# A change to a kernel

A Trainium2 kernel in raw Bass. Each change is traced through the code before it is run; then its result is given, and at the end why.

## The inputs

From the reference program:

~~~python
kernel_name = 'mk_prb_d2_jaxref_r8_069a81'
~~~

The reference program's inputs, by name, type and shape:

~~~text
L0_attn_x: float32 [1, 2048, 128]
L0_attn_Wq: float32 [128, 128]
L0_attn_Wk: float32 [128, 128]
L0_attn_Wv: float32 [128, 128]
L0_attn_Wo: float32 [128, 128]
L0_attn_bo: float32 [128]
L0_ffn_Wqkv: float32 [6, 128, 3072]
L0_ffn_q_scale: float32 [6, 64]
L0_ffn_k_scale: float32 [6, 64]
L0_ffn_Wo: float32 [6, 1024, 128]
L0_ffn_ln_g: float32 [6, 128]
L0_ffn_ln_b: float32 [6, 128]
L0_ffn_W1: float32 [6, 128, 682]
L0_ffn_b1: float32 [6, 682]
L0_ffn_W2: float32 [6, 341, 128]
L0_ffn_b2: float32 [6, 128]
L1_attn_theta_log: float32 [64]
L1_attn_nu_log: float32 [64]
L1_attn_gamma_log: float32 [64]
L1_attn_B_re: float32 [64, 128]
L1_attn_B_im: float32 [64, 128]
L1_attn_C_re: float32 [128, 64]
L1_attn_C_im: float32 [128, 64]
L1_attn_D: float32 [128]
L1_ffn_fast_b: float32 [16, 16]
L1_ffn_w_fc: float32 [512, 128]
L1_ffn_w_proj: float32 [128, 512]
L1_ffn_u: float32 [512, 16]
L1_ffn_v: float32 [16, 128]
L1_ffn_gate: float32 []
~~~

## The kernel

This version passes the check below. Parts that the changes do not touch are left out, as marked.

~~~python
from contextlib import ExitStack
import concourse.bass as bass
import numpy as np
from concourse import mybir
F32 = mybir.dt.float32
BF16 = mybir.dt.bfloat16
ALU = mybir.AluOpType
ACT = mybir.ActivationFunctionType
AX = mybir.AxisListType
P = 128
T = 2048
D = 128
# ... lines 13 to 19 left out
WIN = 32
INNER = HEADS * DH
FF = int(D * 4 * 2 / 3)
# ... lines 23 to 35 left out
def program(nc, a, out):
    ctx = ExitStack()
    with ctx:
# ... lines 39 to 47 left out
        ident = sb("ident", [P, P])
# ... lines 49 to 55 left out
        a_w = sb("a_w", [P, 4 * D])
# ... lines 57 to 60 left out
        l_b = sb("l_b", [P, D])
        l_ct = sb("l_ct", [P, D])
        l_fb = sb("l_fb", [16, 16])
        l_ut = sb("l_ut", [16, 512])
        l_v = sb("l_v", [16, D])
        loaded_a = sem("loaded_a")
        loaded_l = sem("loaded_l")
        w = dict(PS=PS, XT=XT, XN=XN, X0=X0, X1=X1, ident=ident, ident_bf=ident_bf, mean_w=mean_w, eps_c=eps_c,
                      loaded_x=loaded_x, loaded_const=loaded_const, const_ready=const_ready,
                      ident_ready=ident_ready, a_w=a_w, a_bo=a_bo, l_w=l_w, l_vec=l_vec, l_gate=l_gate, l_b=l_b,
# ... lines 71 to 75 left out
def stage_norm_input(nc, a, m):
    PS, XT, XN, X0, X1 = m["PS"], m["XT"], m["XN"], m["X0"], m["X1"]
    with ExitStack() as ctx:
# ... lines 79 to 82 left out
        xin = sb("xin", [P, NT, D])
# ... lines 84 to 96 left out
        def _(sp):
            sp.dma_start(m["ident"][:, :], a["c_ident"]).then_inc(m["loaded_const"], 16)
# ... lines 99 to 102 left out
            sp.dma_start(m["a_w"][:, :], a["a_w"]).then_inc(m["loaded_a"], 16)
# ... lines 104 to 109 left out
        def _(pool):
            pool.memset(m["mean_w"][:, :], 1.0 / D).then_inc(m["const_ready"], 1)
# ... lines 112 to 115 left out
        def _(pe):
            pe.wait_ge(m["loaded_const"], 16)
            pe.wait_ge(m["loaded_x"], 16 * NG)
            for n in range(NT):
                pe.transpose(PS[:, n // 4, (n % 4) * P:(n % 4 + 1) * P], xin[:, n, :], m["ident"][:, :])\
# ... lines 121 to 131 left out
        def _(act):
            for g in range(NG):
                act.wait_ge(turned, 4 * g + 4)
                act.activation(XT[:, g * GT:(g + 1) * GT], PS[:, g, :], ACT.Copy).then_inc(xt_ready, 1)
# ... lines 136 to 145 left out
        def _(dve):
            dve.wait_ge(m["loaded_const"], 16)
            dve.tensor_copy(m["ident_bf"][:, :], m["ident"][:, :]).then_inc(m["ident_ready"], 1)
# ... lines 149 to 154 left out
            for g in range(NG):
                cols = slice(g * GT, (g + 1) * GT)
                dve.tensor_tensor(XN[:, cols], XN[:, cols], sqr[:, cols], ALU.mult).then_inc(xn_ready, 1)
# ... lines 158 to 161 left out
def stage_mixed_attention(nc, a, m):
    PS, XT, XN = m["PS"], m["XT"], m["XN"]
    LH, E = 4, 8
    LW = LH * E
    GW = D - LW
    GH = GW // E
    BLK = 64
    PA = PS[:, 0, :]
    PB = PS[0:LW, 1, :]
    SCO = PS[:, 2:4, :].rearrange("p b n -> p (b n)").rearrange("p (h n) -> p h n", h=LH)
    PTB = PS[:, 4:6, :].rearrange("p b n -> p (b n)")
    QF = PS[0:GW, 6, 0:P]
    CT = PS[:, 6, P:2 * P]
    OG = PS[:, 6, 2 * P:2 * P + GW]
    OL = PS[:, 6, 2 * P + GW:2 * P + GW + LH * (E + 1)].rearrange("p (h e) -> p h e", h=LH)
    CX = PS[0:GW, 7, 0:GW + 1]
    with ExitStack() as ctx:
        def sb(name, shape, dt=F32):
            return ctx.enter_context(nc.sbuf_tensor(name, shape, dt))
        def sem(name):
            return ctx.enter_context(nc.semaphore(name))
        wq_z = sb("wq_z", [P, LH, LW])
        maskf = sb("a_maskf", [P, 2, 2 * P])
        mask = sb("a_mask", [P, 2, 2 * P], BF16)
        bmask = sb("a_bmask", [GW, GW])
        ones = sb("a_ones", [P, 1])
        xs = [sb(f"a_xs{i}", [P, P]) for i in range(2)]
        qk = [sb(f"a_qk{i}", [P, 2 * D]) for i in range(2)]
        kt = [sb(f"a_kt{i}", [LW, P]) for i in range(4)]
        qz = [sb(f"a_qz{i}", [LW, LH, P]) for i in range(2)]
        vx = [sb(f"a_vx{i}", [P, GW + 1]) for i in range(2)]
        vl = [sb(f"a_vl{i}", [P, LH, E + 1]) for i in range(4)]
        qm = [sb(f"a_qm{i}", [P, GH]) for i in range(2)]
        qd = [sb(f"a_qd{i}", [P, GW]) for i in range(2)]
        qe = [sb(f"a_qe{i}", [P, GW]) for i in range(2)]
        qs = [sb(f"a_qs{i}", [P, GH]) for i in range(2)]
        qi = [sb(f"a_qi{i}", [P, GH]) for i in range(2)]
        qf = [sb(f"a_qf{i}", [P, GW]) for i in range(2)]
        ke = [sb(f"a_ke{i}", [P, GW]) for i in range(2)]
        kp = [sb(f"a_kp{i}", [P, GW]) for i in range(2)]
        kf = [sb(f"a_kf{i}", [P, GW]) for i in range(2)]
        qft = [sb(f"a_qft{i}", [GW, P]) for i in range(2)]
        cx = sb("a_cx", [GW, GW + 1])
        cd = sb("a_cd", [GW, 1])
        cr = sb("a_cr", [GW, 1])
        cn = [sb(f"a_cn{i}", [GW, GW]) for i in range(2)]
        mx = sb("a_mx", [P, LH])
        sm = sb("a_sm", [P, LH, 2 * P])
        pr = [sb(f"a_pr{i}", [P, LH, 2 * P]) for i in range(2)]
        pt = sb("a_pt", [P, LH * 2 * P])
        oi = sb("a_oi", [P, LH])
        oc = [sb(f"a_oc{i}", [P, D]) for i in range(4)]
        oct_ = sb("a_oct", [P, P])
        loaded = sem("a_loaded")
        prepared = sem("a_prepared")
        zeroed = sem("a_zeroed")
        pe_sems = ("proj", "qft", "cx", "sc", "pt", "pv", "ct", "out")
        act_sems = ("qk", "kt", "qz", "vx", "vl", "ke", "qe", "qfe", "ex", "pte", "cte")
        dve_sems = ("qm", "qs", "qi", "kf", "cxa", "cda", "cra", "cn", "mx", "sm", "og", "oi", "ol", "xt")
        pool_sems = ("xs", "qd", "qf", "kp")
        sems = {f"{e}_{n}": sem(f"a_{e}_{n}") for e, ns in (
            ("pe", pe_sems), ("act", act_sems), ("dve", dve_sems), ("pool", pool_sems)) for n in ns}
        S = sems
        block = ctx.enter_context(nc.Block())
        TB = 4
        def n_(b, j):
            return b * TB + (CREDIT + j + 1)
        def n2(b, j, i):
            return b * (2 * TB) + (CREDIT + 2 * j + i + 1)
        def credit(eng, names):
            for n in names:
                eng.sem_inc(sems[n], CREDIT)
        def tiles(eng, slot):
            for k in range(TB):
                slot(0, k, lambda lag, k=k: k >= lag)
            with eng.Fori(1, NT // TB) as b:
                for k in range(TB):
                    slot(b, k, lambda lag: True)
            for k in range(3):
                slot(NT // TB, k, lambda lag, k=k: k < lag)
        @block.sync
        def _(sp):
            sp.dma_start(maskf[:, :, :], a["a_mask"]).then_inc(loaded, 16)
            sp.dma_start(bmask[:, :], a["a_bmask"]).then_inc(loaded, 16)
        @block.tensor
        def _(pe):
            def slot(b, k, on_):
                if on_(0):
                    pe.wait_ge(S["pool_xs"], n_(b, k))
                    pe.wait_ge(S["act_vl"], n_(b, k) - 1)
                    x = xs[k % 2][:, :]
                    pe.matmul(PA[:, 0:3 * D], x, m["a_w"][:, 0:3 * D], start=True, stop=True)
                    pe.matmul(PA[0:LW, 3 * D:4 * D], m["a_w"][:, D:D + LW], x, start=True, stop=True)
# ... lines 255 to 267 stand in the diff
                    pe.wait_ge(S["act_pte"], n_(b, j) - 1)
                    for h in range(LH):
                        for c in range(2):
# ... lines 271 to 323 stand in the diff
            pe.wait_ge(m["loaded_a"], 32)
            tiles(pe, slot)
# ... lines 326 to 344 stand in the diff
                    act.wait_ge(S["act_ke"], n - 2)
                    act.activation(qk[i][:, :], PA[:, 0:2 * D], ACT.Copy).then_inc(S["act_qk"], 1)
                    act.wait_ge(S["pe_sc"], n - 2)
                    act.activation(kt[k % 4][:, :], PA[0:LW, 3 * D:4 * D], ACT.Copy).then_inc(S["act_kt"], 1)
                    act.activation(qz[i][:, :, :].rearrange("p h n -> p (h n)"), PB, ACT.Copy)\
                       .then_inc(S["act_qz"], 1)
                    act.wait_ge(S["pe_cx"], n2(b, k - 2, 1))
                    act.activation(vx[i][:, 0:GW], PA[:, 2 * D + LW:3 * D], ACT.Copy).then_inc(S["act_vx"], 1)
                    act.wait_ge(S["pe_pv"], n - 3)
# ... lines 354 to 359 stand in the diff
                    act.wait_ge(S["pool_qd"], n)
                    act.wait_ge(S["pool_qf"], n - 2)
                    act.activation(qe[i][:, :], qd[i][:, :], ACT.Exp).then_inc(S["act_qe"], 1)
                if on_(1):
                    j = k - 1
                    act.wait_ge(S["dve_sm"], n_(b, j))
# ... lines 366 to 376 stand in the diff
        @block.vector
        def _(dve):
            def heads(x, n=GH):
                return x.rearrange("p (h e) -> p h e", h=n)
            def slot(b, k, on_):
                if on_(0):
                    n = n_(b, k)
                    i = k % 2
                    dve.wait_ge(S["act_qk"], n)
                    dve.wait_ge(S["pool_qd"], n - 2)
                    dve.tensor_reduce(qm[i][:, :], heads(qk[i][:, LW:D]), AX.X, ALU.max).then_inc(S["dve_qm"], 1)
                def context(j, i):
                    nb = n2(b, j, i)
                    dve.wait_ge(S["pe_cx"], nb)
                    dve.wait_ge(S["dve_cn"], nb - 1)
                    dve.tensor_tensor(cx[:, :], CX, cx[:, :], ALU.add).then_inc(S["dve_cxa"], 1)
                    dve.wait_ge(S["dve_cxa"], nb)
                    dve.tensor_scalar(cd[:, :], cx[:, GW:GW + 1], 1e-6, None, ALU.add).then_inc(S["dve_cda"], 1)
                    dve.wait_ge(S["dve_cda"], nb)
                    dve.reciprocal(cr[:, :], cd[:, :]).then_inc(S["dve_cra"], 1)
                    dve.wait_ge(S["dve_cra"], nb)
                    dve.scalar_tensor_tensor(out=cn[(i + 1) % 2][:, :], in0=cx[:, 0:GW], scalar=cr[:, 0:1],
                                             in1=bmask[:, :], op0=ALU.mult, op1=ALU.mult).then_inc(S["dve_cn"], 1)
                if on_(1):
                    j = k - 1
                    context(j, 0)
                    n = n_(b, j)
                    dve.wait_ge(S["pe_sc"], n)
                    dve.tensor_reduce(mx[:, :], SCO, AX.X, ALU.max).then_inc(S["dve_mx"], 1)
                    dve.wait_ge(S["dve_mx"], n)
# ... lines 407 to 413 stand in the diff
                    dve.wait_ge(S["act_qe"], n)
                    dve.tensor_reduce(qs[i][:, :], heads(qe[i][:, :]), AX.X, ALU.add).then_inc(S["dve_qs"], 1)
                    dve.wait_ge(S["dve_qs"], n)
                    dve.wait_ge(S["pool_qf"], n - 2)
                    dve.reciprocal(qi[i][:, :], qs[i][:, :]).then_inc(S["dve_qi"], 1)
                    dve.wait_ge(S["act_ke"], n)
                    dve.wait_ge(S["pool_kp"], n)
                    dve.wait_ge(S["pe_cx"], n2(b, k - 2, 1))
                    dve.scalar_tensor_tensor(out=kf[i][:, :], in0=ke[i][:, :], scalar=1.0, in1=kp[i][:, :],
                                             op0=ALU.min, op1=ALU.add).then_inc(S["dve_kf"], 1)
                if on_(3):
                    dve.wait_ge(S["pe_out"], n_(b, k - 3))
                if on_(2):
                    dve.wait_ge(S["pe_pv"], n_(b, k - 2))
                if on_(1):
                    j = k - 1
                    dve.wait_ge(S["pe_cx"], n2(b, j, 1))
                    dve.wait_ge(S["pe_ct"], n_(b, j) - 4)
                    dve.tensor_copy(oc[j % 4][:, LW:D], OG).then_inc(S["dve_og"], 1)
                if on_(2):
                    j = k - 2
                    n = n_(b, j)
                    dve.reciprocal(oi[:, :], OL[:, :, E]).then_inc(S["dve_oi"], 1)
                    dve.wait_ge(S["dve_oi"], n)
                    dve.tensor_tensor(heads(oc[j % 4][:, 0:LW], LH), OL[:, :, 0:E],
                                      oi[:, :].unsqueeze(2).to_broadcast([P, LH, E]), ALU.mult)\
                       .then_inc(S["dve_ol"], 1)
                if on_(3):
                    j = k - 3
# ... lines 443 to 448 stand in the diff
            dve.tensor_copy(mask[:, :, :], maskf[:, :, :]).then_inc(prepared, 1)
            dve.memset(cx[:, :], 0.0).then_inc(prepared, 1)
            dve.memset(cn[0][:, :], 0.0).then_inc(prepared, 1)
            dve.wait_ge(prepared, 3)
            dve.wait_ge(zeroed, 2)
            tiles(dve, slot)
        @block.gpsimd
        def _(pool):
# ... lines 457 to 484 stand in the diff
            pool.memset(kt[3][:, :], 0.0)
            for v in vx:
                pool.memset(v[:, :], 1.0)
            for v in vl:
                last = pool.memset(v[:, :, :], 1.0)
            last.then_inc(zeroed, 1)
            pool.wait_ge(zeroed, 1)
            pool.wait_ge(m["loaded_a"], 32)
            for h in range(LH):
                last = pool.tensor_copy(wq_z[:, h, h * E:(h + 1) * E], m["a_w"][:, h * E:(h + 1) * E])
            last.then_inc(zeroed, 1)
            pool.wait_ge(zeroed, 2)
            tiles(pool, slot)
def stage_layers(nc, a, m):
    PS, X0, X1 = m["PS"], m["X0"], m["X1"]
    QK = [PS[:, 0, :], PS[:, 1, :]]
    VB = PS[:, 2, :]
    TR = PS[:, 3, :]
    PO = PS[:, 4, :]
    SO = PS[:, 5:7, :]
    SC, OC, OE = 0, 2 * 2 * WIN, DH + 1
    AC = PS[:, 7, 0:P]
    with ExitStack() as ctx:
        def sb(name, shape, dt=F32):
            return ctx.enter_context(nc.sbuf_tensor(name, shape, dt))
        def sem(name):
            return ctx.enter_context(nc.semaphore(name))
        wqkv = sb("wqkv", [P, 3 * INNER])
        wo = sb("wo", [P, HEADS // 2, D])
        w1 = sb("w1", [P, 2 * FF])
        w2 = sb("w2", [P, len(FCH), D])
        par = sb("par", [P, NPAR])
        qks = sb("qks", [P, DEPTH, 4 * DH])
        xpos = sb("xpos", [P, 4 * DH])
        rot = sb("rot", [P, NT + 1, 2 * DH])
        kshift = sb("kshift", [P, 1])
        maskf = sb("maskf", [P, 2, P])
        mask = sb("mask", [P, 2, P], BF16)
        half_c = sb("half_c", [P, 8])
        ones = sb("ones", [P, 1])
        xs = [sb(f"xs{i}", [P, WIN + P]) for i in range(2)]
        lay4 = sb("lay4", [P, 4 * DH])
        tab = [sb(f"tab{i}", [P, 4, DH]) for i in range(2)]
        sq = [sb(f"sq{i}", [P, BANK]) for i in range(2)]
        ss = [sb(f"ss{i}", [P, 8]) for i in range(2)]
        sg = [sb(f"sg{i}", [P, 8]) for i in range(2)]
        rn = [sb(f"rn{i}", [P, 8]) for i in range(2)]
        qn = [sb(f"qn{i}", [P, BANK]) for i in range(2)]
        cm = [sb(f"cm{i}", [P, BANK]) for i in range(2)]
        rs = [sb(f"rs{i}", [P, BANK]) for i in range(2)]
        qr = [sb(f"qr{i}", [P, BANK]) for i in range(2)]
        qkt = [sb(f"qkt{i}", [P, 4, WIN + P]) for i in range(UT)]
        vs = [sb(f"vs{i}", [P, 4, 2, DH + 1]) for i in range(4)]
        mx = [sb(f"mx{i}", [P, 2, 2]) for i in range(2)]
        sm = [sb(f"sm{i}", [P, 2, 2, DH]) for i in range(2)]
        pr = [sb(f"pr{i}", [P, 2, P]) for i in range(2)]
        po = [sb(f"po{i}", [P, BANK]) for i in range(2)]
        ri = [sb(f"ri{i}", [P, 2, 2]) for i in range(2)]
        on = [sb(f"on{i}", [P, 2, 2, DH]) for i in range(2)]
        xc = sb("xc", [P, T])
        st = sb("st", [P, T])
        gl = [sb(f"gl{i}", [P, GT]) for i in range(2)]
        hb = [[sb(f"hb{i}_{c}", [P, GT]) for c in range(len(FCH))] for i in range(2)]
        loaded_tab, loaded_qkv, loaded_wo, loaded_mlp = (sem(n) for n in
                                                        ("loaded_tab", "loaded_qkv", "loaded_wo", "loaded_mlp"))
        ready = sem("ready")
        unit_sems = {n: sem("u_" + n) for n in (
            "qk_done", "v_done", "tr_done", "pv_done", "s_done", "wo_done", "po_done",
            "sq_ready", "v_ready", "qkt_ready", "po_ready", "p_ready",
            "ss_ready", "qn_ready", "cm_ready", "qr_ready", "ri_ready", "on_ready", "mx_ready", "sm_ready",
            "kp_ready", "sg_ready", "rn_ready", "rs_ready")}
        S = unit_sems
        x_staged, tab_ready, lay_ready, x1_ready = (sem(n) for n in ("x_staged", "tab_ready", "lay_ready", "x1_ready"))
        mean_done, centred, squared, var_done, logged, rstd_ready, scaled, xn_ready = (
            sem(n) for n in ("f_mean_done", "f_centred", "f_squared", "f_var_done", "f_logged", "f_rstd_ready",
                             "f_scaled", "f_xn_ready"))
        ha_done, hg_done, gl_ready, h_ready, mo_done, x0_ready = (
            sem(n) for n in ("ha_done", "hg_done", "gl_ready", "h_ready", "mo_done", "x0_ready"))
        block = ctx.enter_context(nc.Block())
        def n_unit(l, b, j):
# ... lines 565 to 610 left out
        def _(pe):
            def slot(l, b, k, on_):
# ... lines 613 to 619 left out
                if on_(5):
# ... lines 621 to 625 left out
                    for p in range(2):
                        last = pe.matmul(AC, wo[:, 2 * g + p, :], po[(k - 1) % 2][:, (2 + p) * P:(3 + p) * P],
                                         start=(g == 0 and p == 0), stop=(g == UT - 1 and p == 1))
                    last.then_inc(S["wo_done"], 1)
                def values(windows):
# ... lines 631 to 633 left out
                    for w in windows:
                        for h in range(2):
                            last = pe.matmul(VB[64 * h:64 * h + 64, w * P:(w + 1) * P],
                                             xs[par_][:, WIN * w:WIN * w + 2 * WIN], wv[:, h, :, :],
                                             start=True, stop=True)
                    return last
# ... lines 640 to 642 left out
                if on_(3) or on_(4):
                    pe.wait_ge(S["po_ready"], n_po(l, b, k) - 1)
                    last = None
                    if on_(3):
                        j = k - 3
                        pe.wait_ge(S["p_ready"], n_unit(l, b, j))
                        for p in range(2):
                            last = pe.transpose(PO[:, p * P:(p + 1) * P], pr[j % 2][:, p, :], m["ident"][:, :])
                    if on_(4):
                        j = k - 4
                        pe.wait_ge(S["on_ready"], n_unit(l, b, j))
                        for p in range(2):
                            last = pe.transpose(PO[:, (2 + p) * P:(3 + p) * P],
                                                on[j % 2][:, p, :, :].rearrange("p a b -> p (a b)"), m["ident"][:, :])
                    last.then_inc(S["po_done"], 1)
                if on_(2):
# ... lines 659 to 661 left out
                    for p in range(4):
                        last = pe.transpose(TR[:, p * P:(p + 1) * P], qr[j % 2][:, p * P:(p + 1) * P], m["ident"][:, :])
                    last.then_inc(S["tr_done"], 1)
# ... lines 665 to 681 left out
                if on_(3):
                    j = k - 3
                    for p in range(2):
                        for w in range(4):
                            for h in range(2):
                                rows = slice(64 * h, 64 * h + 64)
                                last = pe.matmul(SO[WIN * w:WIN * w + WIN, h, OC + p * OE:OC + (p + 1) * OE],
                                                 po[k % 2][rows, p * P + WIN * w:p * P + WIN * w + WIN],
                                                 vs[j % 4][rows, w, p, :], start=True, stop=True,
                                                 skip_group_check=True)
                    last.then_inc(S["pv_done"], 1)
# ... lines 693 to 696 left out
                if on_(2):
                    j = k - 2
                    g = j % UT
                    for p in range(2):
                        for w in range(4):
                            for h in range(2):
                                rows = slice(64 * h, 64 * h + 64)
                                last = pe.matmul(SO[WIN * w:WIN * w + WIN, h, SC + p * 64:SC + (p + 1) * 64],
                                                 qkt[g][rows, p, WIN + WIN * w:2 * WIN + WIN * w],
                                                 qkt[g][rows, 2 + p, WIN * w:WIN * w + 2 * WIN],
                                                 start=False, stop=True, skip_group_check=True)
                    last.then_inc(S["s_done"], 1)
            def mlp(l):
# ... lines 710 to 728 left out
                def outp(g):
# ... lines 730 to 732 left out
                    for c, (o, n) in enumerate(FCH):
                        last = pe.matmul(PS[:, 6 + g % 2, :], w2[0:n, c, :], hb[g % 2][c][0:n, :],
                                         start=(c == 0), stop=(c == len(FCH) - 1))
                    last.then_inc(mo_done, 1)
# ... lines 737 to 751 left out
        def _(act):
            def slot(l, b, k, on_):
# ... lines 754 to 764 left out
                if on_(3) or on_(4):
# ... lines 766 to 771 left out
                    act.activation(po[k % 2][:, lo:hi], PO[:, lo:hi], ACT.Copy).then_inc(S["po_ready"], 1)
                if on_(2):
# ... lines 774 to 776 left out
                    act.activation(qkt[j % UT][:, :, WIN:WIN + P], TR.rearrange("p (a b) -> p a b", a=4), ACT.Copy)\
                       .then_inc(S["qkt_ready"], 1)
                if on_(0):
                    act.wait_ge(S["v_done"], n_unit(l, b, k))
                    act.wait_ge(S["pv_done"], n_unit(l, b, k) - 4)
                    act.activation(vs[k % 4][:, :, :, 0:DH], VB.rearrange("p (w r e) -> p w r e", w=4, r=2),
                                   ACT.Copy).then_inc(S["v_ready"], 1)
# ... lines 784 to 807 left out
        def _(dve):
# ... lines 809 to 815 left out
            def heads(x):
                return x.rearrange("p (h e) -> p h e", e=DH)
            def slot(l, b, k, on_):
# ... lines 819 to 828 left out
                if on_(3):
# ... lines 830 to 832 left out
                    dve.tensor_tensor(sm[j % 2][:, :, :, :].rearrange("p r h e -> p h r e"), sc,
                                      mx[j % 2][:, :, :].unsqueeze(3).to_broadcast([P, 2, 2, DH]), ALU.subtract)\
                       .then_inc(S["sm_ready"], 1)
                if on_(4):
# ... lines 837 to 839 left out
                    dve.tensor_tensor(on[j % 2][:, :, :, :].rearrange("p r h e -> p h r e"), o[:, :, :, 0:DH],
                                      ri[j % 2][:, :, :].unsqueeze(3).to_broadcast([P, 2, 2, DH]), ALU.mult)\
# ... lines 842 to 850 left out
                if on_(1):
# ... lines 852 to 856 left out
                    dve.tensor_tensor(heads(qn[i][:, :]), heads(QK[i]),
                                      rn[i][:, :].unsqueeze(2).to_broadcast([P, 8, DH]), ALU.mult)\
# ... lines 859 to 862 left out
                    for s in range(2):
                        last = dve.tensor_tensor(
                            heads(cm[i][:, 256 * s:256 * s + 256]), heads(qn[i][:, 256 * s:256 * s + 256]),
                            tab[(j // UT) % 2][:, 2 * s, :].unsqueeze(1).to_broadcast([P, 4, DH]), ALU.mult)
                    last.then_inc(S["cm_ready"], 1)
                if on_(0):
                    n = n_unit(l, b, k)
                    dve.wait_ge(S["sq_ready"], n)
                    dve.tensor_reduce(ss[k % 2][:, :], heads(sq[k % 2][:, :]), AX.X, ALU.add)\
# ... lines 872 to 876 left out
                if on_(5) and k % UT == 0:
# ... lines 878 to 880 left out
                    for h in range(2):
                        r = slice(64 * h, 64 * h + 64)
                        dve.tensor_tensor(X1[r, bass.ds(t0 + h, P)], AC[r, :], X0[r, bass.ds(t0 + h, P)], ALU.add)\
                           .then_inc(x1_ready, 1)
            def mlp(l):
# ... lines 886 to 891 left out
                for g in range(NG):
                    cols = slice(g * GT, (g + 1) * GT)
                    dve.tensor_tensor(xc[:, cols], xc[:, cols], st[:, cols], ALU.mult).then_inc(scaled, 1)
                    dve.wait_ge(scaled, l * NG + (g + 1))
                    dve.tensor_scalar(xc[:, cols], xc[:, cols], par[:, 0:1], par[:, 1:2], ALU.mult, ALU.add)\
                       .then_inc(xn_ready, 1)
                for g in range(NG):
                    for c, (o, n) in enumerate(FCH):
# ... lines 900 to 904 left out
                        dve.scalar_tensor_tensor(out=hb[g % 2][c][0:n, :], in0=PS[0:n, 2 * c, :],
                                                 scalar=par[0:n, 3 + c:3 + c + 1], in1=gl[i % 2][0:n, :],
                                                 op0=ALU.add, op1=ALU.mult).then_inc(h_ready, 1)
# ... lines 908 to 910 left out
            def residual(l, g):
                dve.wait_ge(mo_done, l * NG + (g + 1))
                for h in range(2):
                    r = slice(64 * h, 64 * h + 64)
# ... lines 915 to 923 left out
        def _(pool):
# ... lines 925 to 928 left out
            for q in qkt:
                last = pool.memset(q[:, :, :], 0.0)
            last.then_inc(lay_ready, 1)
            pool.wait_ge(lay_ready, 1)
            pool.wait_ge(ready, 3)
            def stage(l, b, t):
                if not (isinstance(b, int) and b == 0 and t < 2):
                    pool.wait_ge(S["v_done"], n_unit(l, b, (t - 1) * UT - 1))
                pool.tensor_tensor(xs[t % 2][:, :], X0[:, bass.ds(b * (2 * P) + t * P, WIN + P)],
                                   ones[:, 0:1].to_broadcast([P, WIN + P]), ALU.mult).then_inc(x_staged, 1)
            def table(l, b, t):
                if not (isinstance(b, int) and b == 0 and t < 2):
                    pool.wait_ge(S["cm_ready"], n_unit(l, b, (t - 1) * UT - 1))
                pool.tensor_tensor(
                    tab[t % 2][:, :, :].rearrange("p (s c) e -> p s (c e)", s=2),
                    lay4[:, :].rearrange("p (s n) -> p s n", s=2),
                    rot[:, bass.ds(b * 2 + t, 1), :].to_broadcast([P, 2, 2 * DH]), ALU.mult).then_inc(tab_ready, 1)
            def slot(l, b, k, on_):
                if on_(1):
# ... lines 948 to 953 left out
                    for s in range(2):
                        for h in range(2):
# ... lines 956 to 958 left out
                            last = pool.tensor_tensor(
                                part(rs[i], h), part(qn[i], 1 - h),
                                tab[(j // UT) % 2][:, 2 * s + 1, 32 * h:32 * h + 32].unsqueeze(1)
                                .to_broadcast([P, 4, 32]), ALU.mult)
                    last.then_inc(S["rs_ready"], 1)
                if on_(0):
# ... lines 965 to 969 left out
                    pool.tensor_tensor(qkt[g][:, 2:4, 0:WIN], qkt[g][:, 2:4, P:P + WIN],
                                       kshift[:, 0:1].unsqueeze(2).to_broadcast([P, 2, WIN]), ALU.mult)\
# ... lines 972 to 979 left out
            with pool.Fori(0, DEPTH) as l:
                pool.wait_ge(x0_ready, l * (2 * NG) + CREDIT)
                pool.tensor_tensor(lay4[:, :], xpos[:, :], qks[:, bass.ds(l, 1), :].rearrange("p o n -> p (o n)"),
                                   ALU.mult).then_inc(lay_ready, 1)
# ... lines 984 to 987 left out
def stage_last_layer(nc, a, m, out):
# ... lines 989 to 991 left out
    FC = FH // P
# ... lines 993 to 998 left out
    with ExitStack() as ctx:
# ... lines 1000 to 1004 left out
        hs = sb("l_hs", [P, T])
# ... lines 1006 to 1021 left out
        bs = sb("l_bs", [P, D])
        bt = sb("l_bt", [P, D])
        cs = sb("l_cs", [P, D])
# ... lines 1025 to 1028 left out
        yo = sb("l_yo", [P, NT, D])
# ... lines 1030 to 1058 left out
        def _(pe):
# ... lines 1060 to 1069 left out
            pe.transpose(PS[:, 0, 0:P], bs[:, :], m["ident"][:, :]).then_inc(bt_done, 1)
# ... lines 1071 to 1076 left out
            for c in range(2 * FC):
                last = pe.transpose(PS[:, 2 + c // 4, (c % 4) * P:(c % 4 + 1) * P], wfin[:, c, :], m["ident"][:, :])
            last.then_inc(wt_done, 1)
# ... lines 1080 to 1095 left out
            for n, (s, g) in enumerate(scan):
# ... lines 1097 to 1105 left out
                pe.matmul(PS[:, n % 4, 0:(g + 1) * GT - lo], la[:, s, 0:P],
                          hs[:, lo - (1 << s):(g + 1) * GT - (1 << s)], start=True, stop=True).then_inc(sh_done, 1)
# ... lines 1108 to 1111 left out
            for g in range(NG):
                cols = slice(g * GT, (g + 1) * GT)
                pe.matmul(PS[:, g, :], cs[:, :], hs[:, cols], start=True, stop=False)
                pe.wait_ge(rr_ready, FC * (g + 1))
                for c in range(FC):
                    last = pe.matmul(PS[:, g, :], wtt[:, FC + c, :], rr[:, c, cols], start=False, stop=(c == FC - 1))
                last.then_inc(y_done, 1)
            for g in range(NG):
                pe.wait_ge(yt_ready, g + 1)
                for n in range(4 * g, 4 * g + 4):
                    last = pe.transpose(PS[:, 4 + g, (n % 4) * P:(n % 4 + 1) * P], yt[:, n * P:(n + 1) * P],
                                        m["ident"][:, :])
                last.then_inc(back_done, 1)
        @block.scalar
        def _(act):
# ... lines 1127 to 1138 left out
            act.activation(bt[:, :], PS[:, 0, 0:P], ACT.Copy).then_inc(a_step, 1)
            for s in range(STEPS - 1):
                act.wait_ge(pow_done, s + 1)
                act.activation(la[:, s + 1, :], PS[:, 1, 0:2 * P], ACT.Copy).then_inc(pow_ready, 1)
# ... lines 1143 to 1149 left out
            act.activation(wtt[:, :, :].rearrange("p c n -> p (c n)"), flat(PS[:, 2:4, :]), ACT.Copy)\
               .then_inc(wt_ready, 1)
            act.wait_ge(t1_done, 1)
            act.activation(t1[:, :], PS[0:16, 0, :], ACT.Copy, scale=m["l_gate"][0:16, 0:1]).then_inc(t1_ready, 1)
            for g in range(NG):
                act.wait_ge(bu_done, g + 1)
                act.activation(hs[:, g * GT:(g + 1) * GT], PS[:, 4 + g, :], ACT.Copy).then_inc(bu_ready, 1)
# ... lines 1157 to 1160 left out
            for g in range(NG):
                act.wait_ge(back_done, g + 1)
                act.activation(yo[:, 4 * g:4 * g + 4, :].rearrange("p n d -> p (n d)"), PS[:, 4 + g, :], ACT.Copy)\
                   .then_inc(yo_ready, 1)
        @block.gpsimd
        def _(pool):
            for i in range(NG * FC):
# ... lines 1168 to 1170 left out
                pool.tensor_tensor(r, r, r, ALU.mult).then_inc(rr_ready, 1)
        @block.vector
        def _(dve):
            for g in range(NG):
                for h in range(2):
                    r = slice(64 * h, 64 * h + 64)
# ... lines 1177 to 1185 left out
            chain(dve.tensor_scalar(ang[:, 0:1], ex[:, 1:2], 1.0 / TWO_PI, None, ALU.mult))
            chain(dve.tensor_scalar(ang[:, 1:2], ex[:, 1:2], 1.0 / TWO_PI, 0.25, ALU.mult, ALU.add))
            chain(dve.tensor_scalar(ang[:, :], ang[:, :], ROUND, ROUND, ALU.add, ALU.subtract))
            for i in range(2):
                chain(dve.scalar_tensor_tensor(out=rev[:, i:i + 1], in0=ang[:, i:i + 1], scalar=-TP_HI,
                                               in1=ex[:, 1:2], op0=ALU.mult, op1=ALU.add))
            chain(dve.scalar_tensor_tensor(out=rev[:, :], in0=ang[:, :], scalar=-TP_LO, in1=rev[:, :],
                                           op0=ALU.mult, op1=ALU.add))
            chain(dve.tensor_scalar(rev[:, 1:2], rev[:, 1:2], float(np.pi / 2), None, ALU.add))
            dve.tensor_scalar(rev[:, :], rev[:, :], PI_F, -PI_F, ALU.min, ALU.max).then_inc(lam_sin, 1)
            for g in range(NG):
                cols = slice(g * GT, (g + 1) * GT)
                dve.wait_ge(mean_done, g + 1)
                dve.tensor_tensor(XN[:, cols], XT[:, cols], PS[:, g, :], ALU.subtract).then_inc(centred, 1)
            dve.tensor_scalar(bs[:, :], m["l_b"][:, :], ex[:, 2:3], None, ALU.mult).then_inc(bt_ready, 1)
            dve.wait_ge(lam_exp, 3)
            chain(dve.tensor_scalar(ab[:, 0:1], sc2[:, 1:2], ex[:, 3:4], None, ALU.mult))
            chain(dve.tensor_scalar(ab[:, 1:2], sc2[:, 0:1], ex[:, 3:4], m["l_vec"][:, 3:4], ALU.mult, ALU.mult))
            for h in range(2):
                chain(dve.tensor_scalar(sj[:, 64 * h:64 * h + 64], m["ident"][:, 64 - 64 * h:128 - 64 * h], ab[:, 1:2],
                                        None, ALU.mult))
            dve.scalar_tensor_tensor(out=la[:, 0, 0:P], in0=m["ident"][:, :], scalar=ab[:, 0:1], in1=sj[:, :],
                                     op0=ALU.mult, op1=ALU.add).then_inc(lam_set, 1)
            dve.scalar_tensor_tensor(out=la[:, 0, P:2 * P], in0=m["ident"][:, :], scalar=ab[:, 0:1], in1=sj[:, :],
                                     op0=ALU.mult, op1=ALU.subtract).then_inc(lam_set, 1)
            dve.tensor_scalar(cs[:, :], m["l_ct"][:, :], m["l_vec"][:, 3:4], None, ALU.mult).then_inc(c_ready, 1)
# ... lines 1212 to 1214 left out
            chain(dve.tensor_scalar(wsc[:, 0:FC], wsum[:, 0:FC], 1.0 / D, 1e-5, ALU.mult, ALU.max))
            chain(dve.tensor_scalar(wsc[:, FC:2 * FC], ptot[:, 0:1].to_broadcast([P, FC]), 1.0 / FH, 1e-5,
                                    ALU.mult, ALU.max))
            chain(dve.reciprocal(wsr[:, :], wsc[:, :]))
            wide = [P, 2 * FC, P]
            chain(dve.tensor_tensor(wt[:, :, :], lw[:, :, :], wsr[:, :].unsqueeze(2).to_broadcast(wide), ALU.mult))
# ... lines 1221 to 1224 left out
            dve.tensor_tensor(wfin[:, :, :], wt[:, :, :], wsc[:, :].unsqueeze(2).to_broadcast(wide), ALU.mult)\
# ... lines 1226 to 1229 left out
            for g in range(NG):
                cols = slice(g * GT, (g + 1) * GT)
                dve.tensor_tensor(XN[:, cols], XN[:, cols], sqr[:, cols], ALU.mult).then_inc(xn_ready, 1)
# ... lines 1233 to 1236 left out
            for n, (s, g) in enumerate(scan):
                lo = max(g * GT, 1 << s)
                cols = slice(lo, (g + 1) * GT)
# ... lines 1240 to 1242 left out
                dve.tensor_tensor(hs[:, cols], PS[:, n % 4, 0:(g + 1) * GT - lo], hs[:, cols], ALU.add)\
                   .then_inc(hs_ready, 1)
            for g in range(NG):
                cols = slice(g * GT, (g + 1) * GT)
                dve.wait_ge(y_done, g + 1)
                dve.scalar_tensor_tensor(out=tmp[g % 2][:, :], in0=XN[:, cols], scalar=m["l_vec"][:, 4:5],
                                         in1=PS[:, g, :], op0=ALU.mult, op1=ALU.add).then_inc(yd_ready, 1)
# ... lines 1250 to 1284 left out
def lay_out(x):
# ... lines 1286 to 1292 left out
    w2 = np.zeros((DEPTH, len(FCH) * P, D), np.float32)
# ... lines 1294 to 1304 left out
    return {
        "a_w": np.concatenate([f("L0_attn_W" + c) for c in "qkvo"], 1),
# ... lines 1307 to 1312 left out
        "l_w": np.concatenate([f("L1_ffn_w_fc").reshape(4, P, D).transpose(1, 0, 2),
                               f("L1_ffn_w_proj").reshape(P, 4, P)], 1),
        "l_par": par,
        "l_w2": w2.reshape(DEPTH, len(FCH), P, D).transpose(0, 2, 1, 3).reshape(DEPTH, P, len(FCH) * D),
        "l_wo": np.asarray(x["L0_ffn_Wo"]).reshape(DEPTH, HEADS // 2, P, D).transpose(0, 2, 1, 3)
        .reshape(DEPTH, P, HEADS // 2 * D),
# ... lines 1319 to 1321 left out
_OUTS = [((1, T, D), "float32")]
# ... lines 1323 to 1339 left out
~~~

## The check

Each version is built for the chip and then run in the instruction-level simulator with its race detector on. The run must end, and the outputs must be finite and agree with the reference within bounds. A version can fail by a data race, a semaphore race, a deadlock, NaN or inf, wrong values, a read of memory that it has not written, or a refusal by the build. The simulator fills memory that was never written with NaN and refuses most reads of bytes that still belong to an earlier tile. The race detector takes semaphore waits and drains, with what follows from them, as order. Queue order serves between TensorE's matmuls and transposes, except in the row-tile case below; on another engine it does not order a compute instruction's write after an earlier compute instruction's read, whatever the distance. It also counts as data races, when nothing orders them, two engines on one PSUM bank and 32-partition quadrant, reads included; two matmuls from different row tiles of one tiling mode into one bank and quadrant; and two Pool instructions in which different Q7 cores both read or both write the same 16 partitions, the cores being counted from each operand's start partition. A wait on an engine's compute instruction covers its earlier compute instructions. Most reads of SBUF or PSUM bytes last written under another tensor's name are refused, padding included.

## Change 1, to the kernel above

~~~diff
--- before.py
+++ after.py
@@ -255,13 +255,6 @@
                     for h in range(LH):
                         last = pe.matmul(PB[:, h * P:(h + 1) * P], wq_z[:, h, :], x, start=True, stop=True)
                     last.then_inc(S["pe_proj"], 1)
-                if on_(1):
-                    j = k - 1
-                    pe.wait_ge(S["pool_qf"], n_(b, j))
-                    pe.wait_ge(S["dve_og"], n_(b, j) - 1)
-                    pe.wait_ge(S["dve_ol"], n_(b, j) - 2)
-                    pe.wait_ge(S["dve_xt"], n_(b, j) - 3)
-                    pe.transpose(QF, qf[j % 2][:, :], m["ident"][:, :]).then_inc(S["pe_qft"], 1)
                 if on_(2):
                     j = k - 2
                     pe.wait_ge(S["act_ex"], n_(b, j))
@@ -271,53 +264,63 @@
                             last = pe.transpose(PTB[:, (2 * h + c) * P:(2 * h + c + 1) * P],
                                                 pr[j % 2][:, h, c * P:(c + 1) * P], m["ident"][:, :])
                     last.then_inc(S["pe_pt"], 1)
+                if on_(1) or on_(3):
+                    if on_(2):
+                        pe.wait_ge(S["dve_og"], n_(b, k - 2))
+                    pe.wait_ge(S["dve_ol"], n_(b, k - 3))
+                    pe.wait_ge(S["dve_xt"], n_(b, k - 4))
                 if on_(1):
                     j = k - 1
-                    def linear(i):
-                        rows = slice(BLK * i, BLK * i + BLK)
-                        pe.wait_ge(S["act_qfe"], n_(b, j))
-                        pe.wait_ge(S["dve_cn"], n2(b, j, i) - 1)
-                        pe.matmul(OG[rows, :], qft[j % 2][:, rows], cn[i][:, :], start=True, stop=True)
-                        pe.wait_ge(S["dve_kf"], n_(b, j))
-                        pe.wait_ge(S["act_vx"], n_(b, j))
-                        pe.matmul(CX, kf[j % 2][rows, :], vx[j % 2][rows, :], start=True, stop=True)\
-                          .then_inc(S["pe_cx"], 1)
-                    linear(0)
-                    pe.wait_ge(S["act_kt"], n_(b, j))
-                    pe.wait_ge(S["act_qz"], n_(b, j))
-                    pe.wait_ge(S["dve_sm"], n_(b, j) - 1)
+                    pe.wait_ge(S["pool_qf"], n_(b, j))
+                    pe.transpose(QF, qf[j % 2][:, :], m["ident"][:, :]).then_inc(S["pe_qft"], 1)
+                if on_(3):
+                    pe.transpose(CT, oc[(k - 3) % 4][:, :], m["ident"][:, :]).then_inc(S["pe_ct"], 1)
+                def scores(hs):
+                    j = k - 1
                     first = isinstance(b, int) and b == 0 and j == 0
-                    for h in range(LH):
+                    for h in hs:
                         pe.matmul(SCO[:, h, :], m["ident_bf"][:, :], mask[:, 0 if first else 1, :],
                                   start=(h % 2 == 0), stop=False, skip_group_check=True)
-                    for h in range(LH):
+                    for h in hs:
                         for c in range(2):
                             last = pe.matmul(SCO[:, h, c * P:(c + 1) * P], qz[j % 2][:, h, :],
                                              kt[(j - 1 + c) % 4][:, :], start=False, stop=True,
                                              skip_group_check=True)
-                    last.then_inc(S["pe_sc"], 1)
-                    linear(1)
+                    return last
+                def linear(i):
+                    j = k - 1
+                    rows = slice(BLK * i, BLK * i + BLK)
+                    pe.wait_ge(S["dve_cn"], n2(b, j, i) - 1)
+                    pe.matmul(OG[rows, :], qft[j % 2][:, rows], cn[i][:, :], start=True, stop=True)
+                    pe.wait_ge(S["dve_kf"], n_(b, j))
+                    pe.wait_ge(S["act_vx"], n_(b, j))
+                    pe.matmul(CX, kf[j % 2][rows, :], vx[j % 2][rows, :], start=True, stop=True)\
+                      .then_inc(S["pe_cx"], 1)
+                if on_(1):
+                    pe.wait_ge(S["act_kt"], n_(b, k - 1))
+                    pe.wait_ge(S["act_qz"], n_(b, k - 1))
+                    pe.wait_ge(S["dve_sm"], n_(b, k - 1) - 1)
+                    scores((0, 1))
+                    pe.wait_ge(S["act_qfe"], n_(b, k - 1))
+                if on_(3):
+                    pe.wait_ge(S["act_cte"], n_(b, k - 3))
+                if on_(1):
+                    linear(0)
+                if on_(3):
+                    pe.matmul(CT, m["a_w"][:, 3 * D:4 * D], oct_[:, :], start=True, stop=True).then_inc(S["pe_out"], 1)
+                if on_(1):
+                    scores((2, 3)).then_inc(S["pe_sc"], 1)
                 if on_(2):
                     j = k - 2
                     pe.wait_ge(S["act_pte"], n_(b, j))
                     pe.wait_ge(S["act_vl"], n_(b, j))
-                    if not on_(1):
-                        pe.wait_ge(S["dve_og"], n_(b, k - 2))
-                        pe.wait_ge(S["dve_ol"], n_(b, k - 3))
-                        pe.wait_ge(S["dve_xt"], n_(b, k - 4))
                     for h in range(LH):
                         for c in range(2):
                             last = pe.matmul(OL[:, h, :], pt[:, (2 * h + c) * P:(2 * h + c + 1) * P],
                                              vl[(j - 1 + c) % 4][:, h, :], start=(c == 0), stop=(c == 1))
                     last.then_inc(S["pe_pv"], 1)
-                if on_(3):
-                    j = k - 3
-                    pe.wait_ge(S["dve_ol"], n_(b, j))
-                    if not on_(2):
-                        pe.wait_ge(S["dve_xt"], n_(b, j) - 1)
-                    pe.transpose(CT, oc[j % 4][:, :], m["ident"][:, :]).then_inc(S["pe_ct"], 1)
-                    pe.wait_ge(S["act_cte"], n_(b, j))
-                    pe.matmul(CT, m["a_w"][:, 3 * D:4 * D], oct_[:, :], start=True, stop=True).then_inc(S["pe_out"], 1)
+                if on_(1):
+                    linear(1)
             credit(pe, ["pe_" + n for n in pe_sems])
             pe.wait_ge(prepared, 3)
             pe.wait_ge(zeroed, 2)
@@ -326,19 +329,9 @@
         @block.scalar
         def _(act):
             def slot(b, k, on_):
-                if on_(1):
-                    j = k - 1
-                    act.wait_ge(S["pe_qft"], n_(b, j))
-                    act.wait_ge(S["pe_cx"], n2(b, j - 2, 1))
-                    act.activation(qft[j % 2][:, :], QF, ACT.Copy).then_inc(S["act_qfe"], 1)
-                if on_(2):
-                    j = k - 2
-                    act.wait_ge(S["pe_pt"], n_(b, j))
-                    act.wait_ge(S["pe_pv"], n_(b, j) - 1)
-                    act.activation(pt[:, :], PTB, ACT.Copy).then_inc(S["act_pte"], 1)
-                if on_(0):
-                    n = n_(b, k)
-                    i = k % 2
+                n = n_(b, k)
+                i = k % 2
+                if on_(0):
                     act.wait_ge(S["pe_proj"], n)
                     act.wait_ge(S["pool_qd"], n - 2)
                     act.wait_ge(S["pool_kp"], n - 2)
@@ -354,6 +347,22 @@
                     act.activation(vl[k % 4][:, :, 0:E],
                                    PA[:, 2 * D:2 * D + LW].rearrange("p (h e) -> p h e", h=LH), ACT.Copy)\
                        .then_inc(S["act_vl"], 1)
+                if on_(3):
+                    act.wait_ge(S["pe_ct"], n_(b, k - 3))
+                if on_(1):
+                    j = k - 1
+                    act.wait_ge(S["pe_qft"], n_(b, j))
+                    act.wait_ge(S["pe_cx"], n2(b, j - 2, 1))
+                    act.activation(qft[j % 2][:, :], QF, ACT.Copy).then_inc(S["act_qfe"], 1)
+                if on_(3):
+                    act.wait_ge(S["pe_out"], n_(b, k - 3) - 1)
+                    act.activation(oct_[:, :], CT, ACT.Copy).then_inc(S["act_cte"], 1)
+                if on_(2):
+                    j = k - 2
+                    act.wait_ge(S["pe_pt"], n_(b, j))
+                    act.wait_ge(S["pe_pv"], n_(b, j) - 1)
+                    act.activation(pt[:, :], PTB, ACT.Copy).then_inc(S["act_pte"], 1)
+                if on_(0):
                     act.wait_ge(S["act_qk"], n)
                     act.wait_ge(S["dve_kf"], n - 2)
                     act.activation(ke[i][:, :], qk[i][:, D + LW:2 * D], ACT.Exp).then_inc(S["act_ke"], 1)
@@ -366,11 +375,6 @@
                     act.wait_ge(S["pe_pt"], n_(b, j) - 2)
                     act.activation(pr[j % 2][:, :, :], sm[:, :, :], ACT.Exp, scale=float(E) ** -0.5)\
                        .then_inc(S["act_ex"], 1)
-                if on_(3):
-                    j = k - 3
-                    act.wait_ge(S["pe_ct"], n_(b, j))
-                    act.wait_ge(S["pe_out"], n_(b, j) - 1)
-                    act.activation(oct_[:, :], CT, ACT.Copy).then_inc(S["act_cte"], 1)
             credit(act, ["act_" + n for n in act_sems])
             act.wait_ge(zeroed, 2)
             tiles(act, slot)
@@ -407,7 +411,6 @@
                     dve.wait_ge(S["act_ex"], n - 1)
                     dve.tensor_tensor(sm[:, :, :], SCO, mx[:, :].unsqueeze(2).to_broadcast([P, LH, 2 * P]),
                                       ALU.subtract).then_inc(S["dve_sm"], 1)
-                    context(j, 1)
                 if on_(0):
                     n = n_(b, k)
                     i = k % 2
@@ -443,6 +446,8 @@
                     cols = bass.ds(b * (TB * P) + j * P, P)
                     dve.scalar_tensor_tensor(out=XT[:, cols], in0=CT, scalar=m["a_bo"][:, 0:1], in1=XT[:, cols],
                                              op0=ALU.add, op1=ALU.add).then_inc(S["dve_xt"], 1)
+                if on_(1):
+                    context(k - 1, 1)
             credit(dve, ["dve_" + n for n in dve_sems])
             dve.wait_ge(loaded, 32)
             dve.wait_ge(m["loaded_a"], 32)
@@ -457,28 +462,30 @@
             def heads(x):
                 return x.rearrange("p (h e) -> p h e", h=GH)
             def slot(b, k, on_):
-                if on_(0):
-                    n = n_(b, k)
-                    i = k % 2
+                n = n_(b, k)
+                i = k % 2
+                if on_(0):
                     pool.wait_ge(S["pe_proj"], n - 2)
                     pool.tensor_tensor(xs[i][:, :], XN[:, bass.ds(b * (TB * P) + k * P, P)],
                                        ones[:, 0:1].to_broadcast([P, P]), ALU.mult).then_inc(S["pool_xs"], 1)
+                if on_(1):
+                    j = k - 1
+                    pool.wait_ge(S["dve_qi"], n - 1)
+                    pool.wait_ge(S["act_qe"], n - 1)
+                    pool.wait_ge(S["pe_qft"], n - 3)
+                    pool.tensor_tensor(heads(qf[j % 2][:, :]), heads(qe[j % 2][:, :]),
+                                       qi[j % 2][:, :].unsqueeze(2).to_broadcast([P, GH, E]), ALU.mult)\
+                        .then_inc(S["pool_qf"], 1)
+                if on_(0):
                     pool.wait_ge(S["act_qk"], n)
                     pool.wait_ge(S["dve_qm"], n)
                     pool.wait_ge(S["act_qe"], n - 2)
+                    pool.wait_ge(S["dve_kf"], n - 2)
                     pool.tensor_tensor(heads(qd[i][:, :]), heads(qk[i][:, LW:D]),
                                        qm[i][:, :].unsqueeze(2).to_broadcast([P, GH, E]), ALU.subtract)\
                         .then_inc(S["pool_qd"], 1)
-                    pool.wait_ge(zeroed, 1)
-                    pool.wait_ge(S["dve_kf"], n - 2)
                     pool.tensor_scalar(kp[i][:, :], qk[i][:, D + LW:2 * D], 0.0, None, ALU.max)\
                         .then_inc(S["pool_kp"], 1)
-                    pool.wait_ge(S["dve_qi"], n)
-                    pool.wait_ge(S["act_qe"], n)
-                    pool.wait_ge(S["pe_qft"], n - 2)
-                    pool.tensor_tensor(heads(qf[i][:, :]), heads(qe[i][:, :]),
-                                       qi[i][:, :].unsqueeze(2).to_broadcast([P, GH, E]), ALU.mult)\
-                        .then_inc(S["pool_qf"], 1)
             credit(pool, ["pool_" + n for n in pool_sems])
             pool.memset(ones[:, :], 1.0)
             pool.memset(wq_z[:, :, :], 0.0)
~~~

### Trace

1. Hunks in order.
 - PE hunk 1 removes the early QF transpose and its waits (`pool_qf`, `dve_og`, `dve_ol`, `dve_xt`).
 - PE hunk 2 puts a joint wait, the QF transpose and the CT transpose (all bank 6) after the PTB transposes. It splits scores into heads (0,1) in bank 2 and (2,3) in bank 3. It places `linear(0)`, then the out matmul, then scores (2,3), then PV, then `linear(1)`.
 - ACT hunks move the projection copies first, then `qft`, `oct_`, `pt`, then `ke`/`qe`/`ex`. A `pe_ct` wait comes before the `qft` copy.
 - DVE hunks move `context(j, 1)` to the slot's end.
 - The Pool hunk moves `qf` to lag 1 (tile k-1 in slot k), moves the `dve_kf` wait up, and drops `pool.wait_ge(zeroed, 1)` inside the slot.

2. PE, first joint wait. Bank 6 holds QF, CT, OG and OL. Can PE write QF or CT in slot k while DVE still reads bank 6 for slot k-1? DVE slot k-1 reads OG (tile k-2), OL (k-3) and CT (k-4). The waits are `dve_og` n_(b,k-2), `dve_ol` n_(b,k-3) and `dve_xt` n_(b,k-4): exactly those three. At k=1 there is no earlier OG, and the other two targets are CREDIT-1 and CREDIT-2, met by the credits. At the tail, NT+1 has on_(2) and on_(3), so all three run. NT+2 has only on_(3); the `dve_ol` wait covers any earlier DVE read. Closed.

3. Does the CT transpose read a complete `oc[(k-3)%4]`? OL's write to columns 0:LW is signalled by `dve_ol`(k-3), and the OG write of the same tile ran one DVE slot earlier, so that wait covers it. The buffer is refilled by `tensor_copy(oc[j % 4][:, LW:D], OG)` only after `pe_ct` n-4. Closed.

4. ACT against PE on bank 6. ACT reads QF after `pe_qft`, but PE issues the CT transpose straight afterwards. Would they collide? For on_(3) ACT first runs `act.wait_ge(S["pe_ct"], n_(b, k - 3))`, so both transposes are finished. PE then writes only bank 2 (`scores((0, 1))`) until `act_qfe`(k-1) and `act_cte`(k-3) are met; `linear(0)`, the out matmul and PV follow. At NT+1 there is no `linear`, but PE still waits `act_cte` before out and PV. At k=1,2 only QF is live and `act_qfe` guards it. Closed.

5. DVE against PE and ACT on bank 6. DVE reads come after `pe_out`(k-3), `pe_pv`(k-2) and `pe_cx` n2(b,k-1,1). The last is now PE's last instruction of the slot, and matmuls complete in order according to the Trainium skill's TensorE page, so every bank 6 write of slot k is done. PE had already waited for the ACT reads. At NT+1 `pe_pv` is last and at NT+2 `pe_out` is last. Closed.

6. Written-bits. A matmul with `start=True` clears a whole bank per quadrant, as the Trainium skill's PSUM page states. Scores: h=0 starts bank 2, h=1 overwrites where the bits are clear, and the four products add. Then h=2 starts bank 3 with no effect on bank 2. `linear(0)` and out use banks 6 and 7 between the halves. In bank 6 each PV pair (c=0, c=1) is adjacent, so no foreign start falls inside a pair; `linear(1)` starts only after all pairs. Starts clear bits, not data, so CT, OG rows 0:64 and OL survive. Values hold.

7. Row tiles. CX takes `kf` rows 0:64 in `linear(0)` and 64:128 in `linear(1)`, both into bank 7. Are they ordered other than by queue? `linear(1)` waits `dve_cn` n2(b,j,1)-1, which is `context(j,0)`'s increment, and that context waited `pe_cx` of `linear(0)`. The next tile's `linear(0)` waits `context(j,1)`'s `dve_cn`. The same waits order DVE's read of CX before each rewrite. The K=32 score products all use row tile 0. Closed.

8. Scores against DVE. Both halves follow the `dve_sm`(k-2) wait; DVE's `mx` and `sm` reads follow `pe_sc`, placed on the second half, whose completion covers the first. `qz[k%2]` and `kt[k%4]` are rewritten after `pe_sc` n-2. For tile 0, `kt[(0-1)%4]` = `kt[3]`, zeroed by Pool; ACT first writes it at k=3 after `pe_sc`(1). Closed.

9. ACT buffers. `qft[j%2]` is rewritten after `pe_cx`(j-2,1); `oct_` after `pe_out`(k-4); `pt` after `pe_pv`(k-3). PTB is rewritten after `act_pte` n-1. `qe[i]` is rewritten after `pool_qf` n-2; that Pool instruction waited `dve_qi`, so DVE's `qs` read of `qe` and its `qi` read of `qs` precede too. Closed.

10. Pool lag. In slot k, n-1 is tile k-1: `dve_qi` and `act_qe` of k-1 are waited. `qf[(k-1)%2]` was last read by the transpose of k-3, and `pe_qft` n-3 is that tile. At k=NT on_(1) alone runs with n for NT, so tile NT-1 is produced. `kp[i]` is guarded by `dve_kf` n-2 and `qd[i]` by `act_qe` n-2. Was the in-slot `zeroed` wait needed? `pool.wait_ge(zeroed, 2)` before `tiles(pool, slot)` already exceeds 1. These operands are full 128-partition tiles, so each Q7 core keeps its own 16 partitions. Closed.

11. DVE reorder. `context(j,1)` rewrites `cn[0]` after `pe_cx`(j,1), which is past `linear(0)`'s read. `context(j,0)` rewrites `cn[1]` after `pe_cx`(j,0), past `linear(1)` of j-1. `cx`, `cd` and `cr` follow the `dve_cn` nb-1 wait and the chain waits. The single `oi` is rewritten after `pe_pv`(k-2), which follows PE's `dve_ol`(k-3) wait, so the earlier `ol` read is ordered. `mx` is rewritten after `pe_sc`, which follows `dve_sm` of j-1. Closed.

12. Deadlock, slot k in the middle, say 5.
 - Pool `xs`(5) leads to PE proj(5), then ACT copies.
 - Pool `qf`(4) needs `qi`(4) and `qe`(4) from slot 4. PE's joint wait needs DVE reads of slot 4, which need `pe_cx`(3,1) from PE slot 4.
 - PE emits `pe_qft`(4), `pe_ct`(2), scores (0,1); ACT gives `qfe`, `cte`, `pte`.
 - `linear(0)` needs `context(3,1)`, at DVE slot 4's end, and `kf`(4) from DVE slot 4. Out and scores (2,3) follow.
 - DVE `context(4,0)` needs only `linear(0)`; it frees `linear(1)`. PV needs `act_pte`(3), already issued before ACT's `qe`.
 - ACT `qe`(5) needs Pool `qd`(5), which needs `qm`(5), first in DVE slot 5. ACT `ex`(4) needs `dve_sm`(4), which needs `pe_sc`(4).
 - DVE `kf`(5) needs ACT `ke`/`qe`(5) and Pool `kp`(5), which do not wait on it. Its later wait `pe_cx`(4,1) is free by then.
 No edge returns to its start. At the first trips the targets sit at or below CREDIT. CREDIT's value is on an omitted line; the smallest targets here (CREDIT-2 or so) are met once the credits are given. At the tail every engine uses the same `on_` lags, so each wait has its producer.

13. Build. Operands, shapes and buffers are the old ones; `n` and `i` hoisted in ACT and Pool are only expressions, and the nested functions take `b` and `k` from the slot. No new operand form appears.

14. Nothing found fails. The riskiest new access is ACT's QF read beside PE's CT transpose in bank 6; `act.wait_ge(S["pe_ct"], n_(b, k - 3))` with PE's `act_qfe`/`act_cte` waits closes it. Forecast: the version passes.

Verdict before the run: it passes the check (chance of passing: 90 in 100).

### Result

The version passed the check.

## Why change 1 passed

A near version deadlocked:

~~~text
DeadlockException: Deadlock detected!
simulate(): machine quiescent with 6 timeline(s) still parked — deadlock:
  The program has branches, so an instruction said to be still to come may never run.
  Core 0: PE is stuck at I-738 (EventSemaphore, just before kernel.py:276): a_dve_og (Sem148) is 24 and must be >= 25. Everything found on this core that adds to it has run; DVE I-1457 (TensorCopy, kernel.py:434) is the last in program order.
[cut]
~~~

From that version to this one:

~~~diff
--- before.py
+++ after.py
@@ -266,5 +266,6 @@
                     last.then_inc(S["pe_pt"], 1)
                 if on_(1) or on_(3):
-                    pe.wait_ge(S["dve_og"], n_(b, k - 2))
+                    if on_(2):
+                        pe.wait_ge(S["dve_og"], n_(b, k - 2))
                     pe.wait_ge(S["dve_ol"], n_(b, k - 3))
                     pe.wait_ge(S["dve_xt"], n_(b, k - 4))
~~~

The place that the near version broke is PE's joint wait before the bank 6 transposes. It runs under `if on_(1) or on_(3):`, but `dve_og` of tile k-2 has a producer only when `on_(2)` holds, so `if on_(2):` around `pe.wait_ge(S["dve_og"], n_(b, k - 2))` keeps it right.

With T = 2048 and P = 128 there are 16 tiles, and the last drain slot has b = 4, k = 2. There `on_(3)` is true and `on_(1)`, `on_(2)` are false.

The near version still waited for `n_(4, 0)` = 16 + CREDIT + 1, a tile 16 that does not exist. The message shows `a_dve_og` at 24 needing 25, with everything that adds to it already run. That fits CREDIT = 8 plus 16 copies of OG.

In that slot the other two targets are `n_(4, -1)` = 24 and `n_(4, -2)` = 23, both reached. No ordering is lost: the last OG copy precedes, on DVE, the last `dve_ol`, which PE still awaits. Elsewhere the `dve_og`, `dve_ol` and `dve_xt` waits cover DVE's bank 6 reads. ACT's `act.wait_ge(S["pe_ct"], n_(b, k - 3))` and PE's `act_qfe` and `act_cte` waits keep ACT and PE apart in that bank.

The deciding rule, that a wait whose target the credits do not meet needs a producer for its tile, comes from the code and the message.

On a chip. No chip run of this version is shown, and a pass in the simulator leaves that open.

The trace in hindsight. The forecast was right. Step 2 decided it: it ran the drain slots and saw that NT+2 has `only on_(3)`, though for that slot it weighed only the ordering of reads and never computed the unreachable `dve_og` target of 25. Its ``the `dve_ol` wait covers any earlier DVE read`` is too wide: in each DVE slot the CT read that raises `dve_xt` comes after `dve_ol`, so in NT+2 it is the kept `dve_xt` wait that covers the CT read of tile 14.

Step 12 is inexact in `smallest targets here (CREDIT-2 or so)`: `dve.wait_ge(S["pe_ct"], n_(b, j) - 4)` at j = 0 gives CREDIT-3. Its `same on_ lags, so each wait has its producer` does not follow: the near version shared those lags and hung, because a wait's guard must not admit a target that its producers and the credits do not reach.

CREDIT stood on an omitted line; the message's 24 fits 8. The passing run settles that doubt and the bank 6 orderings in the simulator.

To carry over. When waits of several pipeline lags are merged under one condition, compute each target in the last drain slots and check that a producer exists for that tile, since a shared guard can admit a slot whose tile does not exist.
